# A change to a kernel

A Trainium2 kernel in Tile. Each change is traced through the code before it is run; then its result is given, and at the end why.

## The inputs

From the reference program:

~~~python
kernel_name = 'mk_xattn_seq_d1_seqx_r2_d3dc25'
_drawn_inputs = setup_inputs
def setup_inputs(seed: int=0):
    np.random.seed(seed)
    _w = jnp.asarray
    def _rec_inputs():
        import jax
        import jax.numpy as jnp
        _rk = jax.random.key(seed)
        x = -0.0003929 + 0.9999 * jax.random.normal(jax.random.fold_in(_rk, 1), (8, 512, 1024), jnp.float32)
        _lenS = 512 - jax.random.randint(jax.random.fold_in(_rk, 7), (8,), 0, max(1, 512 // 4) + 1, jnp.int32)
        _lenS2 = 512 - jax.random.randint(jax.random.fold_in(_rk, 8), (8,), 0, max(1, 512 // 4) + 1, jnp.int32)
        _ctx_2048P = jax.random.normal(jax.random.fold_in(_rk, 11), (8, 16, 1024), jnp.float32)
        _ctx_2048c = jax.random.dirichlet(jax.random.fold_in(_rk, 511), 0.3 * jnp.ones((16,), jnp.float32), (8, 512))
        _ctx_2048t = jnp.einsum('bsk,bkd->bsd', _ctx_2048c, _ctx_2048P)
        _ctx_2048t = _ctx_2048t * jax.lax.rsqrt(jnp.mean(jnp.square(_ctx_2048t)) + 1e-12) * 0.953939
        ctx_2048 = 2.81802e-05 + 1.00001 * (_ctx_2048t + 0.3 * jax.random.normal(jax.random.fold_in(_rk, 611), (8, 512, 1024), jnp.float32))
        return (x, ctx_2048)
    x, ctx_2048 = _rec_inputs()
    def _L0_xattn_setup():
        import jax, jax.numpy as jnp
        import numpy as np
        B, C1, C2, N = (8, 512, 512, 1024)
        D = C2 // 8
        key = jax.random.key(seed)
        ks = jax.random.split(key, 8)
        s1 = 1.0 / np.sqrt(C1)
        s2 = 1.0 / np.sqrt(C2)
        return {'x1': jax.random.normal(ks[0], (B, C1, N), jnp.float32), 'x2': jax.random.normal(ks[1], (B, C2, N), jnp.float32), 'Wq': jax.random.uniform(ks[2], (D, C1), jnp.float32, -s1, s1), 'bq': jax.random.uniform(ks[3], (D,), jnp.float32, -s1, s1), 'Wk': jax.random.uniform(ks[4], (D, C2), jnp.float32, -s2, s2), 'bk': jax.random.uniform(ks[5], (D,), jnp.float32, -s2, s2), 'Wv': jax.random.uniform(ks[6], (C1, C2), jnp.float32, -s2, s2), 'bv': jax.random.uniform(ks[7], (C1,), jnp.float32, -s2, s2)}
    _L0_xattn_all = _L0_xattn_setup()
    _L0_xattn_in = {k: v for k, v in _L0_xattn_all.items() if k in ('Wq', 'bq', 'Wk', 'bk', 'Wv', 'bv')}
    del _L0_xattn_all
    return {'x': x, 'ctx_2048': ctx_2048, 'L0_xattn_Wq': _L0_xattn_in['Wq'], 'L0_xattn_bq': _L0_xattn_in['bq'], 'L0_xattn_Wk': _L0_xattn_in['Wk'], 'L0_xattn_bk': _L0_xattn_in['bk'], 'L0_xattn_Wv': _L0_xattn_in['Wv'], 'L0_xattn_bv': _L0_xattn_in['bv']}
def setup_inputs(seed=0):
    import zlib
    import numpy as np
    out = dict(_drawn_inputs(seed))
    spreads = {}
    factors = {'L0_xattn_bq': 2.746, 'L0_xattn_bk': 8.0}
    for name, (base, spread) in spreads.items():
        noise = np.random.default_rng([zlib.crc32(name.encode()), seed]).standard_normal(out[name].shape)
        drawn = base * np.exp(spread * noise) if base else spread * noise
        out[name] = jnp.asarray(drawn.astype(out[name].dtype))
    for name, factor in factors.items():
        out[name] = (out[name] * factor).astype(out[name].dtype)
    return out
~~~

## The kernel

This version passes the check below. Parts that the changes do not touch are left out, as marked.

~~~python
from contextlib import ExitStack
import concourse.bass as bass
import concourse.tile as tile
from concourse import mybir
from concourse.bass import ts
from concourse.bass_isa import ReduceOp
from concourse._compat import with_exitstack
F32 = mybir.dt.float32
AF = mybir.ActivationFunctionType
ALU = mybir.AluOpType
@with_exitstack
def kernel_body(
# ... lines 13 to 22 left out
):
# ... lines 24 to 33 left out
    sb = ctx.enter_context(tc.tile_pool(name="sb", bufs=1))
# ... lines 35 to 75 left out
    class Batch:
        def __init__(self, b):
            self.b = b
            self.a, self.e, self.t, self.y, self.o = {}, {}, {}, {}, {}
            self.mx, self.top, self.den, self.few, self.rden, self.row = {}, {}, {}, {}, {}, {}
# ... lines 81 to 186 left out
    def highest(s, h, halves=True):
        if halves:
            fold_halves(s, h, ALU.max)
        s.top[h] = sb.tile([P, H], F32, tag="top", name=f"top_{s.b}_{h}", bufs=2)
        nc.gpsimd.partition_all_reduce(s.top[h], s.mx[h][:, 0, :], P, ReduceOp.max)
    def total(s, h):
        fold_halves(s, h, ALU.add)
        reduce_total(s, h)
# ... lines 195 to 220 left out
    def invert(s, h):
        few = s.few[h]
        s.row[h] = row = dram.tile([1, H], F32, tag="row", name=f"row_{s.b}_{h}")
        to = row.rearrange("o (p f) -> (o p) f", p=P)
        if h == 0 and s.b > 1:
            nc.vector.tensor_tensor(few[:, 0, :], few[:, 0, :], few[:, 1, :], ALU.add)
            to = row.rearrange("o (z p f) -> (o p) z f", z=2, p=D)
        nc.vector.reciprocal(few, few)
        nc.gpsimd.dma_start(to, few)
# ... lines 230 to 233 left out
    def shares(s, h):
        invert(s, h)
        spread(s, h)
    def first_exponentials(s, g, i):
        e = s.e[0][:, g, i, :]
        nc.vector.tensor_tensor(e, e, s.top[0], ALU.subtract)
        nc.scalar.activation(e, e, AF.Exp)
    def lower(s, h, i):
        e = s.e[h][:, :, i, :]
        top = s.top[h].unsqueeze(1).to_broadcast([P, 2, H])
        nc.vector.tensor_tensor(e, e, top, ALU.subtract)
    def turn_top(s):
        nc.scalar.mul(s.top[0], s.top[0], -1.0)
    def lower_late(s):
        top = s.top[0].unsqueeze(1).to_broadcast([P, 2, H])
        nc.gpsimd.dma_start(s.e[0][:, :, 3, :], top, accum_op=ALU.add)
    def copy_22(s, j):
        if j == 0:
            s.y["22"] = sb.tile([P, 2, H], F32, tag="y22", name=f"y22_{s.b}")
        nc.scalar.copy(s.y["22"][:, j, :], s.bank["a", j])
# ... lines 254 to 277 left out
    def copy_t4(s, parts=(0, 2)):
        if parts[0] == 0:
            s.t["T4"] = sb.tile([P, MH, H], F32, tag="eT4", name=f"eT4_{s.b}")
        t4 = s.t["T4"]
        for i in parts:
            nc.scalar.mul(t4[:, i : i + 2, :], s.t["21"][:, i : i + 2, :], -1.0)
# ... lines 284 to 350 left out
    HALVES = left, right = slice(0, H // 2), slice(H // 2, H)
# ... lines 352 to 362 left out
    def multiply(s, stage, i, left, right, n_k, hook=None, rows=range(2)):
# ... lines 364 to 369 left out
        for j in rows:
# ... lines 371 to 375 left out
            for k in range(n_k):
                nc.tensor.matmul(
                    ps,
                    left[ka][:, k, ts(j, P)],
                    right[kb][:, k, :],
# ... lines 381 to 485 left out
        of = {k: ps_s.tile([P, H], F32, tag="s", name=f"ps_i{i}{k}_{s.b}")[:, left] for k in ks}
# ... lines 487 to 499 left out
    def multiply_573(s):
# ... lines 501 to 506 left out
        v = sb.tile([P, H], F32, tag="top", name=f"vo73_{s.b}", bufs=2)
        v7, v3, copy = v[:, left], v[:, right], nc.scalar.copy
        u5 = s.tmp[5] = sb.tile([P, 2, H], F32, tag="u5", name=f"uo5_{s.b}")
        a0, a1, d0, d1 = ([x[:, left], x[:, right]] for x in (*a, *d))
# ... lines 511 to 530 left out
        for x in ORDER573:
# ... lines 532 to 546 left out
            elif x[0] == 4:
# ... lines 548 to 553 left out
                ps, j, n = ((a[0], 0, slice(0, H)), (last, 1, left), (a[1], 1, right))[part]
# ... lines 555 to 590 left out
    def multiply_all_573(s, hook):
# ... lines 592 to 594 left out
        v = sb.tile([P, H], F32, tag="top", name=f"vo73_{s.b}", bufs=2)
        v7, v3 = v[:, left], v[:, right]
# ... lines 597 to 599 left out
        inner_product(s, "o6", 3, a0[:, right], False)
# ... lines 601 to 606 left out
        steps = {
# ... lines 608 to 611 left out
            (7, 5): (chain, False, [c0[:, right], c1[:, right]]),
            (7, 4): (c1[:, left], False, []),
            (7, 3): (c0[:, right], False, []),
            (3, 6): (chain_3, False, [u3[:, 1, left]]),
            (3, 5): (chain_3, False, [u3[:, 0, right], u3[:, 1, right]]),
            (3, 2): (a0[:, left], False, []),
            (3, 3): (a0[:, right], False, []),
# ... lines 619 to 628 left out
                    copy(u5[:, j, :], ps)
                continue
            ps, opens, copies = steps[i, z]
            inner_product(s, f"o{i}", z, ps, opens, *copies)
            hook((i, z))
        def complete(b1, v):
            b = b1.rearrange("p (a n) -> p a n", a=2)
            nc.vector.tensor_tensor(b, b, v.unsqueeze(1).to_broadcast([P, 2, H // 2]), ALU.add)
        s.complete = lambda: complete(c1, v7), lambda: complete(u3[:, 1, :], v3)
    def multiply_57(s, hook):
        s.inner["o7"] = inner_w["o7"]
        on, fresh = o_bank(s, "a"), o_bank(s, "c")
        bank = [ps_a.tile([P, H], F32, tag=f"{fresh}{j}", name=f"ps_o{fresh}{j}_{s.b}_7") for j in range(2)]
        s.bank[fresh, 0], s.bank[fresh, 1] = b0, b1 = bank
        chain, third = inner_parts(s, "o7")
        if s.one:
            v = sb.tile([P, H], F32, tag="top", name=f"vo7_{s.b}", bufs=2)[:, left]
        else:
            v = sb.tile([P, 2, H], F32, tag="aI3", name=f"vo7_{s.b}")[:, 0, left]
        s.tmp[5] = sb.tile([P, 2, H], F32, tag="u5", name=f"uo5_{s.b}")
        def plain(i, j, *ks):
            ps, (ka, kb) = s.bank[on, j], (("S1", "T1"), ("S4", "22"))[i == 3]
            for k in ks:
                nc.tensor.matmul(
                    ps,
                    w[ka][:, k, ts(j, P)],
                    s.y[kb][:, k, :],
                    start=False,
                    stop=i == 3 and k == 1,
                    skip_group_check=True,
                )
            if i == 5 and 1 in ks:
                nc.scalar.copy(s.tmp[5][:, j, :], ps)
        plain(5, 0, 0, 1)
        inner_product(s, "o7", 1, chain, True, b0[:, left])
        inner_product(s, "o7", 7, third, True, v)
        hook(0)
        plain(5, 1, 0)
        inner_product(s, "o7", 6, chain, False, b1[:, left])
        hook(1)
        inner_product(s, "o7", 2, b0[:, left], False)
        plain(5, 1, 1)
        inner_product(s, "o7", 5, chain, False, b0[:, right])
        inner_product(s, "o7", 4, b1[:, left], False)
        nc.scalar.copy(b1[:, right], chain)
        plain(3, 0, 0)
        inner_product(s, "o7", 3, b0[:, right], False)
        plain(3, 0, 1)
        plain(3, 1, 0, 1)
        def complete():
            b = b1.rearrange("p (a n) -> p a n", a=2)
            nc.vector.tensor_tensor(b, b, v.unsqueeze(1).to_broadcast([P, 2, H // 2]), ALU.add)
        return complete
    def multiply_seeded(s, i, v_tag, hooks={}, bank=None):
        bank = bank or MULT[i][2]
        def fresh(j):
            s.bank[bank, j] = ps = ps_a.tile(
                [P, H], F32, tag=f"{bank}{j}", name=f"ps_y{bank}{j}_{s.b}_{i}"
            )
            return ps
        b0 = fresh(0)
        if s.six and i == 2:
            chain = ps_s.tile([P, H], F32, tag="s", name=f"ps_i{i}chain_{s.b}")[:, left]
            third = s.third
        else:
            chain, third = s.parts if s.six and i == 6 else inner_parts(s, i)
        if s.six and i == 1:
            s.third = third
            v = s.v1 = sb.tile([P, H // 2], F32, tag="v1", name=f"v1_{s.b}")
        elif v_tag == "top" or s.b == B - 1 and v_tag == "r":
            v = sb.tile([P, H], F32, tag="top", name=f"v{i}_{s.b}", bufs=2)[:, left]
        else:
            v = sb.tile([P, 2, H], F32, tag=v_tag, name=f"v{i}_{s.b}")[:, 0, left]
        seeded = s.six and i in (2, 6, 5)
        if seeded and i == 5:
            nc.scalar.copy(third, s.v6)
        def step(z, ps, opens, out=None, of=None):
            inner_product(s, i, z, ps, opens)
            if out is not None:
                nc.scalar.copy(out, of)
            if z in hooks:
                hooks[z]()
        step(1, chain, True, b0[:, left], chain)
        step(7, third, not seeded, v, third)
        if s.six and i == 6:
            s.v6 = v
        b1 = fresh(1)
        step(6, chain, False, b1[:, left], chain)
        step(2, b0[:, left], False)
        step(5, chain, False, b0[:, right], chain)
        step(4, b1[:, left], False, b1[:, right], chain)
        step(3, b0[:, right], False)
        def complete(b1=b1):
            b = b1.rearrange("p (a n) -> p a n", a=2)
            nc.vector.tensor_tensor(b, b, v.unsqueeze(1).to_broadcast([P, 2, H // 2]), ALU.add)
        return complete
    def begin_6(s):
        s.parts = inner_parts(s, 6)
        nc.scalar.copy(s.parts[1], s.v1)
    ORDER41 = (
        (4, 1), ("o1", 7), ("o1", 1), (4, 7), (4, 6), ("o1", 6), (4, 2),
        ("o1", 2), ("o1", 4), ("o1", 5), (4, 5), ("o1", 3), (4, 4), (4, 3),
    )
    ORDER41_6 = (
        (4, 1), (4, 7), (4, 6), (4, 2, 0), ("o1", 7), ("o1", 1), (4, 2, 1), (4, 5, 0),
        ("o1", 6), ("o1", 2), (4, 5, 1), ("o1", 4), ("o1", 5), (4, 4), ("o1", 3), (4, 3),
    )
    ORDER41_7 = (
        (4, 1), (4, 7), ("o1", 7), ("o1", 1), (4, 6), ("o1", 6), ("o1", 2),
        (4, 2), (4, 5), ("o1", 4), ("o1", 5), (4, 4), ("o1", 3), (4, 3),
    )
    ORDER41_3 = (
        *ORDER41[:-2], (4, 4), ("o6", 1), (4, 3), ("o6", 6), ("o6", 7), ("o6", 2), ("o6", 4), ("o6", 5),
    )
    def multiply_41(s, hook=None):
        s.inner["o1"] = inner_w["o1"]
        last = s.b == B - 1
        *inner, four0, four1 = (
            ps_s.tile([P, H], F32, tag="s", name=f"ps_i4{k}_{s.b}")
            for k in (() if last else ("third", "chain") if s.three else ("chain", "third")) + ("b0", "b1")
        )
        if s.three:
            inner.reverse()
            s.inner["o6"] = inner_w["o6"]
        to, grow = "ac" if last else "ca"
        c, a = (
            [ps_a.tile([P, H], F32, tag=f"{k}{j}", name=f"ps_o{k}{j}_{s.b}_1") for j in range(2)] for k in (to, grow)
        )
        a0, a1 = ([x[:, left], x[:, right]] for x in a)
        for j in range(2):
            s.bank["four", j], s.bank[to, j], s.bank[grow, j] = (four0, four1)[j], c[j], a[j]
        if last:
            v = sb.tile([P, H], F32, tag="top", name=f"v41_{s.b}", bufs=2)
        else:
            v = sb.tile([P, 2, H], F32, tag="r", name=f"v41_{s.b}")[:, 0]
        v4, v1, copy = v[:, left], v[:, right], nc.scalar.copy
        c0, c1, f0, f1 = ([x[:, left], x[:, right]] for x in (*c, four0, four1))
        if last:
            chain = f0[1]
            steps = {
                (4, 1): (chain, True, []),
                (4, 7): (f0[0], False, [(v4, f0[0]), (f0[0], chain)]),
                (4, 5): (chain, False, [(f1[1], chain)]),
                (4, 4): (f1[0], False, []),
            }
        else:
            chain, third = inner[0][:, left], inner[1][:, left]
            if s.six:
                nc.scalar.mul(third, s.v6, -1.0)
            steps = {
                (4, 1): (chain, True, [(f0[0], chain)]),
                (4, 7): (third, not s.six, [(v4, third)]),
                (4, 5): (chain, False, [(f0[1], chain)]),
                (4, 4): (f1[0], False, [(f1[1], chain)]),
            }
        steps |= {
            (4, 6): (chain, False, [(f1[0], chain)]),
            (4, 2): (f0[0], False, []),
            (4, 3): (f0[1], False, []),
            ("o1", 7): (c1[1], True, []),
            ("o1", 1): (c1[0], False, [(c0[0], c1[0]), (v1, c1[1])]),
            ("o1", 6): (c1[0], False, [(c1[1], c1[0])]),
            ("o1", 2): (c0[0], False, []),
            ("o1", 4): (c1[0], False, []),
            ("o1", 5): (c1[1], False, [(c0[1], c1[1])]),
            ("o1", 3): (c0[1], False, []),
        }
        def complete(b1, v):
            b = b1.rearrange("p (a n) -> p a n", a=2)
            nc.vector.tensor_tensor(b, b, v.unsqueeze(1).to_broadcast([P, 2, H // 2]), ALU.add)
        steps |= {
            ("o6", 2): (a0[0], False, []),
            ("o6", 4): (a1[0], False, []),
            ("o6", 3): (a0[1], False, []),
        }
# ... lines 804 to 918 left out
        if hook is None and k in ("12", "22"):
# ... lines 920 to 928 left out
    def finish(s):
        for j, n in ((0, slice(0, H)), (1, right)):
# ... lines 931 to 936 left out
        s.mx[h] = sb.tile([P, 2, H], F32, tag="eT2", name=f"sum_{s.b}_{h}")
        nc.scalar.copy(s.mx[h], s.e[h][:, :, 0, :])
    def sums(s, h):
        for i in range(1, MH):
            fold(s, h, i, "sum", ALU.add)
        total(s, h)
# ... lines 943 to 967 left out
    def head(s):
# ... lines 969 to 992 left out
        tiles = range(CT)
        head_queries(s, x1_sb, 0, slice(0, H), "c1")(*tiles)
        head_keys(s, left, "c0")(*tiles)
        more_keys = head_keys(s, right, "a0")
# ... lines 997 to 1004 left out
        copies[1]()
        more_queries = [head_queries(s, x1_sb, 1, n) for n in HALVES]
        more_queries[0](0, 1)
        for i, bank in ((2, "a"), (3, "c")):
            copy = scores(s, 0, i, bank)
            for g in range(2):
                nc.vector.tensor_tensor(f[:, 0, :], f[:, 0, :], copy.ps[g], ALU.max)
            if i == 2:
                copy()
        copy(0)
        nc.vector.tensor_copy(s.e[0][:, 1, 3, :], copy.ps[1])
        highest(s, 0, halves=False)
        sum_a(s, "S1")
        more_queries[0](2, 3)
        more_queries[1](*tiles)
        load_x(states[1], x1)
        s.a["S3"] = sb.tile([P, MH, C // 2], F32, tag="a21", name=f"aS3_{s.b}", bufs=2)
        nc.scalar.mul(s.a["S3"], s.a["21"], -1.0)
        add_11(s, "S3")
        copies = [scores(s, 1, 0, parts=(left,)), scores(s, 1, 1, "c", parts=(left,))]
        for copy in copies:
            copy.score(right)
        copies.append(scores(s, 1, 2))
        copies.pop(0)()
        copies.append(scores(s, 1, 3))
        for g in range(2):
            for i in range(MH):
                first_exponentials(s, g, i)
        for copy in copies:
            copy()
        fold(s, 0, 1, "sum", ALU.add)
        fold(s, 0, 2, "sum", ALU.add)
        fold(s, 1, 1, "max", ALU.max)
    def head_second(s, n):
        fold(s, 1, 2, "max", ALU.max)
        value_sums("S1", "S2")
        fold(s, 1, 3, "max", ALU.max)
        evict = queries(n)
        load_x(n, x2)
        evict()
        highest(s, 1)
        sum_a(s, "S2")
        value_sums("S3")
        for i in range(MH - 1):
            exponentials(s, 1, i)
    def scores_and(n, h, i_bank, bank, project):
        for i in range(MH):
            if n.b == B - 1 and h == 0 and i == 3:
                scores(n, h, i, "a")()
            else:
                scores(n, h, i, bank if i == i_bank else None)()
        return project()
    def nothing():
        pass
    def period(s, n, nn, nnn):
        late = s.b >= 1
        five = late and n is not None
        def first(i, rows=range(2)):
            multiply(s, "y", i, s.a, s.t, MH, rows=rows)
        def second(i):
            if i == 1:
                multiply_o1(s)
            else:
                multiply(s, "o", i, w, s.y, 2)
        def next_queries():
            evict = queries(nn, None if s.six else "c0")
            load_x(nn, x2)
            if late:
                return evict
            evict()
        def next_keys():
            keys(nn)
            if nnn:
                load_x(nnn, x1)
        def scores_0(*sums):
            then = scores_and(n, 0, 1 + s.six, "c", next_queries if nn else nothing)
            if s.six:
                add_t4(s)
                copy_u6(s, 0)
                copy_u6(s, 1)
# ... lines 1085 to 1090 stand in the diff
                sums_7, = sums
                if nn is None:
                    next(sums_7)
                weave(sums_7, folds(n, 0, "max", ALU.max))
                highest(n, 0)
            return then
        def while_11(j):
            if five and j == 0 and nn:
                exponential(n, 0, 3)
        def while_57(j):
            if nn:
                exponential(n, 1, j)
            elif j == 0:
                exponential(n, 0, 3)
            else:
                exponential(n, 1, 0)
        def while_41(x):
            if x == ("o1", 6):
                exponential(n, 0, 2)
                copy_yt4(s, 0)
            elif x == ("o1", 5):
                copy_yt4(s, 1)
        def while_573(x):
            i = {(7, 1): 0, (3, 6): 1, (3, 5): 2}.get(x)
            if i is not None:
                exponential(n, 1, i)
                if i == 0:
                    open_t(n)
                elif i == 1:
                    sum_t3(n, 0)
                else:
                    exponential(n, 1, 3)
                    early_s2()
        def early_s2():
            negate(n, "S2")
            add_11(n, "S2")
        if not s.t:
            open_t(s)
        if s.b == 0:
            multiply(s, "y", 1, s.a, s.t, MH)
            head_second(s, n)
            half_sums(s, slice(0, 1), "T1", "T2")
            half_sums(s, slice(1, 2), "T1", "T2")
            exponentials(s, 1, MH - 1)
            half_sums(s, slice(2, 3), "T1", "T2")
            copied_s4(s)
            add_s4(s)
            copy_t4(s)
            half_sums(s, slice(3, 4), "T1", "T2")
            fold(s, 0, 3, "sum", ALU.add)
            weave(left_stream(s, 5, s.a["S1"], "i2"))
            first(2)
            total(s, 0)
            evict_y(s, "11")
            more_keys = keys_parts(n)
            more_keys(0, 1, 2, 3)
            load_x(nn, x1)
            load_a(n, "11")
            parts_6(s, 0)
            parts_6(s, 2)
            sum_e(s, "T3")
            weave(right_stream(s, 5, s.t["T1"], "y21", "u5"))
            total_1(s)
            add_t4(s)
            load_a(n, "21", "22")
            scores_0()
            shares(s, 0)
            weave(left_stream(s, 7, s.a["S3"], "yT4"), right_stream(s, 7, s.t["T3"], "yT1", "yT2"))
            complete_5 = multiply_seeded(s, 5, "r")
            value_sums("S4")
            weave(left_stream(s, 3, s.a["S4"], "aI3"), right_stream(s, 3, s.t["22"], "eT1"))
            complete_5()
            complete_7 = multiply_seeded(s, 7, "y12")
            fold(n, 0, 1, "max", ALU.max)
            complete_7()
            copy_7(s, 0)
            fold(n, 0, 2, "max", ALU.max)
            fold(n, 0, 3, "max", ALU.max)
            highest(n, 0)
            shares(s, 1)
            complete_3 = multiply_seeded(s, 3, "r", {7: lambda: copy_7(s, 1)}, "c")
            join_67(s)
            evict_y(s, "22")
            weave(left_values("o7", "21"))
            lower(n, 0, 0)
            lower(n, 0, 1)
            complete_3()
            evict_t3(s)
            weave(left_stream(s, 4, s.a["22"], "a12"), right_stream(s, 4, s.t["T4"], "eT2"))
            scale_y(s, "11", "T3", "22")
        else:
            complete_1 = multiply_seeded(s, 1, "y11", {
                2: lambda: exponential(s, 1, 3) if s.b == 1 else None,
                4: lambda: copied_s4(s),
                6: lambda: begin_t1(s, 2) if (s.six or s.lent) and s.b > 2 else None,
            })
            early = s.b > 1 and n is not None
            if not s.six:
                complete_1()
            sum_e(s, *(("T2 of T3",) if s.six and s.b > 1 or s.lent else ("T2",) if early else ("T1", "T2")))
            if s.six and s.b > 1 or s.lent:
                end_t1(s)
            sums_5 = (
                left_stream(s, 5, s.a["S1"], "i2"),
                right_stream(s, 5, s.t["T1"], *(("aI3", "y21") if s.six else ("yT1", "yT2") if s.lent else ("y21", "u1"))),
            )
            sums_7 = right_stream(s, 7, s.t["T3"], *(("y21", "u1") if s.lent else ("yT1", "yT2")))
            if s.lent:
                sums_5, sums_7 = (sums_5[0], sums_7), sums_5[1]
            if not early:
                sum_t3(s, 0)
                if n:
                    sum_t3(s, 2)
                else:
                    t3 = s.t["T3"][:, 2:4, :]
                    nc.vector.tensor_tensor(t3, t3, s.t["22"][:, 2:4, :], ALU.add)
            if s.six:
                add_s4(s)
# ... lines 1209 to 1220 stand in the diff
                    weave(sums_5[0])
                weave(*sums_5)
            if n is None:
                invert(s, 0)
                spread(s, 0)
                weave(left_stream(s, 7, s.a["S3"], "yT4"))
            complete_2 = multiply_seeded(
                s, 2, "yT1" if s.six else "y22", {
                    7: lambda: begin_6(s) if s.six else None, 5: lambda: copy_u1(s, 0), 4: lambda: copy_u1(s, 1)
                }
            )
            if n is None:
                copy_t4(s)
                add_t4(s)
                inner_left(s, 4, s.a["22"], "a12")
            if s.b > 1:
                total_1(s)
            complete_2()
            evict_y(s, "11")
            if early:
                invert(s, 0)
            if s.six:
                copy_t4(s, (0,))
                multiply_seeded(s, 6, "top", {6: lambda: copy_t4(s, (2,))})
            else:
                if n:
                    copy_t4(s)
                    add_t4(s)
                first(6)
            if s.six:
                weave(left_stream(s, 7, s.a["S3"], "yT4"), sums_7)
                if s.b == 1:
                    total_1(s)
            else:
                if n:
                    weave(left_stream(s, 7, s.a["S3"], "yT4"))
            if n:
                if nn is None:
                    spread(s, 0)
                evict_q = scores_0(*(sums_5 if s.six else (sums_7,)))
                if nn:
                    spread(s, 0)
            if n is None:
                weave(sums_7, left_stream(s, 3, s.a["S4"], "aI3"))
            if s.six:
                complete_7 = multiply_seeded(s, 7, "y12", {6: evict_q})
            else:
                complete_5 = multiply_seeded(s, 5, "top", {6: evict_q} if five and nn else {}, "a")
            if n and nn is None:
                weave(left_stream(s, 3, s.a["S4"], "aI3"))
            if not s.six:
                complete_5()
            if s.b > 1 and not s.six:
                shares(s, 1)
            if n is None:
                for leave in s.leave:
                    leave()
            if n:
                sums_3 = right_stream(s, 3, s.t["22"], "eT2" if s.six else "eT1")
                if s.six:
                    weave(left_stream(s, 3, s.a["S4"], "a12"))
                    if s.b > 1:
                        spread(s, 1)
                    else:
                        shares(s, 1)
                    complete_7()
                    weave(sums_3)
                else:
                    next(sums_3)
                    if s.b == 1:
                        shares(s, 1)
                    weave(*([left_stream(s, 3, s.a["S4"], "aI3")] if nn else []), sums_3)
                lower(n, 0, 0)
            else:
                inner_right(s, 3, s.t["22"], "eT1")
            hooks = {}
            if s.six:
                lower(n, 0, 1)
# ... lines 1299 to 1305 stand in the diff
                hooks[7] = lambda: copy_7(s, 1)
                copy_7(s, 0)
            if n:
                hooks |= {6: lambda: exponential(n, 0, 0), 4: lambda: exponential(n, 0, 1)}
            if n and not s.six:
                lower(n, 0, 1)
            if n and nn is None:
                scale_y(s, "11")
                inner_right(s, "o1", s.y["11"], "i2")
            complete_3 = multiply_seeded(s, 3, "r", hooks, "c")
            if s.six:
                lower(n, 0, 2)
                turn_top(n)
                nc.gpsimd.dma_start(s.y["22"], s.tmp[6], accum_op=ALU.add)
                lower_late(n)
            if n is None:
                scale_y(s, "11")
                inner_right(s, "o1", s.y["11"], "i2")
            if n is None:
                right_4 = right_stream(s, 4, s.t["T4"], "eT2")
                next(right_4)
            if not s.six:
                join_67(s)
                evict_y(s, "22")
            if n is None:
                weave(right_4)
            if n:
                weave(left_stream(s, 4, s.a["22"], "aI3" if s.six else "a12"), right_stream(s, 4, s.t["T4"], "eT1" if s.six else "eT2"))
            if s.three:
                scale_y(s, "11")
                inner_right(s, "o1", s.y["11"], "i2")
            complete_3()
            evict_t3(s)
        if n:
            if s.b:
                load_a(n, "11")
            if nn is None:
                load_x(n, x1)
            if nn:
                scores_and(n, 1, 2, "a", nothing)
            else:
                scores(n, 1, 0)()
                scores(n, 1, 1)()
                third = scores(n, 1, 2, "a")
                third(0)
                scores(n, 1, 3)()
                third(1)
            if s.b == 0:
                exponential(n, 0, 0)
            if nn:
                if s.b:
                    begin_s1(n)
                    end_s1(n)
                next_keys()
        if five and nn is None:
            scale_y(s, "T3")
            fold(n, 1, 1, "max", ALU.max)
            sum_y(s, "T2")
            fold(n, 1, 2, "max", ALU.max)
        elif s.three:
            scale_y(s, "T3")
            fold(n, 1, 1, "max", ALU.max)
            sum_y(s, "T2")
            fold(n, 1, 2, "max", ALU.max)
            fold(n, 1, 3, "max", ALU.max)
            inner_right(s, "o6", s.y["T2"], sb.tile([P, 4, 1, H // 2], F32, tag="u5", name=f"eIo6_{s.b}"))
            both = sb.tile([P, 2, 4, 1, H // 2], F32, tag="eT2", name=f"eIo37_{s.b}")
            inner_right(s, "o7", s.y["T3"], both[:, 1])
            scale_y(s, "22")
        elif five:
            scale_y(s, "11")
            weave(
                right_stream(s, "o1", s.y["11"], "i2"),
                in_turn(singly(lambda: scale_y(s, "T3")), folds(n, 1, "max", ALU.max, 2)),
            )
            sum_y(s, "T2")
            fold(n, 1, 2, "max", ALU.max)
        else:
            if late:
                scale_y(s, "T3", "22")
# ... lines 1386 to 1388 left out
        hooks = {}
        if s.b == 0:
            hooks = {6: lambda: exponential(n, 0, 1)}
# ... lines 1392 to 1414 left out
        else:
            complete_4 = multiply_seeded(s, 4, "r", hooks)
# ... lines 1417 to 1484 left out
                    singly(lambda: lower(n, 1, 2), lambda: lower(n, 1, 3) if nn else sum_y(s, "T4")),
                )
        if n is None:
            inner_right(s, "o3", s.y["22"], "eT2")
            multiply_573(s)
        elif s.three:
            weave(products)
            complete_7, complete_3 = s.complete
        elif late:
            complete_7 = multiply_57(s, while_57)
            if five:
                if nn is None:
                    exponential(n, 1, 1)
                exponential(n, 1, 2)
                if nn:
                    exponential(n, 1, 3)
                early_s2()
        else:
            complete_7 = multiply_57(s, lambda j: early_s2() if j else None)
            add_11(n, "S3")
            exponentials(n, 1, 0)
        if n is None:
            pass
        elif s.three:
            sums_2 = left_stream(n, 2, n.a["12"], "aI3")
            sums_n1 = right_stream(n, 1, n.e[0][:, 0], "yT2", "yT1")
            for stream in (sums_2, sums_n1, sums_2, sums_n1):
                next(stream)
        elif late:
            if s.six:
                sums_n1 = right_stream(n, 1, n.e[0][:, 0], "yT2", "yT1")
                next(sums_n1)
            complete_7()
        else:
            complete_7()
        if n:
            leave = evict_o(s, "22", between=complete_7 if s.three else None)
            if nn is None:
                lower(n, 1, 3)
        if five:
            if not s.three:
                open_t(n)
            if nn:
                if not n.six and not n.lent:
                    sum_e(n, "T1")
                if not s.three:
                    sum_t3(n, 0)
                sum_t3(n, 2)
                if n.six or n.lent:
                    begin_t1(n, 0)
                    if not s.three:
                        begin_t1(n, 2)
        if five and not n.six:
            leave()
        if s.b == 0:
            exponentials(n, 1, 1)
            exponentials(n, 1, 2)
        if n:
            if s.three:
                weave(sums_2)
                complete_3()
                weave(sums_n1)
                last = evict_o(s, "12")
                weave(right_stream(n, 2, n.e[0][:, 1], "eT4"))
            else:
                weave(
                    in_turn(
                        sums_n1 if s.six else right_stream(n, 1, n.e[0][:, 0], "yT1", "yT2"),
                        singly(*([lambda: lower(n, 1, 3)] if s.b == 0 else [])),
                        right_stream(n, 2, n.e[0][:, 1], "eT4"),
                    ),
                    left_stream(n, 2, n.a["12"], "aI3"),
                )
                last = evict_o(s, "12")
                if nn is None:
                    exponential(n, 1, 3)
            if five:
                negate(n, "S3")
                add_11(n, "S3")
            n.leave = [last, leave] if n.six and five else [last] if five else [leave, last]
# ... lines 1565 to 1572 stand in the diff
    inner_w = {}
    states = [Batch(b) for b in range(B)] + [None, None, None]
    with tc.manual_schedule():
        head(states[0])
        for b in range(B):
            period(*states[b : b + 4])
_OUT = (8, 512, 1024)
def kernel(x, ctx_2048, L0_xattn_Wq, L0_xattn_bq, L0_xattn_Wk, L0_xattn_bk, L0_xattn_Wv, L0_xattn_bv):
    import numpy as _np
    import concourse.bacc as _bacc
    import concourse.tile as _tile
    from concourse.bass_utils import run_bass_kernel_spmd as _run
    w = _np.stack([_np.asarray(L0_xattn_Wq), _np.asarray(L0_xattn_Wk)]).reshape(2, 64, 4, 128).transpose(3, 0, 2, 1)
    w = w.reshape(128, 2, 256)
    bqk = _np.stack([_np.asarray(L0_xattn_bq), _np.asarray(L0_xattn_bk)] * 2).reshape(2, 2, 64).transpose(0, 2, 1)
    bqk = bqk.reshape(128, 2, 1)
    bv = _np.asarray(L0_xattn_bv).reshape(2, 2, 128).transpose(2, 0, 1)
    laid = {
        "x1": _np.asarray(x),
        "x2": _np.asarray(ctx_2048),
        "x2T": _np.asarray(ctx_2048).reshape(8, 2, 256, 2, 4, 128).transpose(0, 1, 3, 5, 4, 2),
        "x1h": _np.asarray(x)[0, :, :512],
        "x2h": _np.asarray(ctx_2048)[0].reshape(512, 2, 2, 256).transpose(2, 0, 1, 3).reshape(2, 512, 512),
        "wqk": _np.concatenate([w, bqk, bv, _np.zeros((128, 2, 13), _np.float32)], axis=2).transpose(1, 0, 2),
        "wvT": _np.asarray(L0_xattn_Wv).reshape(2, 256, 2, 2, 128).transpose(0, 2, 4, 3, 1),
    }
    nc = _bacc.Bacc("TRN2", target_bir_lowering=False, num_devices=1)
    arrays, args = {}, []
    for name, a in laid.items():
        a = _np.ascontiguousarray(a)
        arrays[f"in_{name}_dram"] = a
        args.append(nc.dram_tensor(f"in_{name}_dram", a.shape, mybir.dt.from_np(a.dtype), kind="ExternalInput").ap())
    args.append(nc.dram_tensor("out_0_dram", _OUT, F32, kind="ExternalOutput").ap())
    with _tile.TileContext(nc) as tc:
        kernel_body(tc, *args)
    r = _run(nc, [arrays], core_ids=[0])
    return r.results[0]["out_0_dram"]
~~~

## The check

Each version is built for the chip and then run in the instruction-level simulator with its race detector on. The run must end, and the outputs must be finite and agree with the reference within bounds. A version can fail by a data race, a semaphore race, a deadlock, NaN or inf, wrong values, a read of memory that it has not written, or a refusal by the build. The simulator fills memory that was never written with NaN and refuses most reads of bytes that still belong to an earlier tile. Tile gives a tile its slot at its first write; tiles of one tag take their slots in the order in which the code first writes them, while other ready work may be reordered; a deadlock over slots is found when the kernel is built.

## Change 1, to the kernel above

~~~diff
--- before.py
+++ after.py
@@ -1085,6 +1085,8 @@
                 nc.gpsimd.dma_start(s.tmp[6], s.tmp[1], accum_op=ALU.add)
                 early = [lambda: None] * 3 + [lambda: invert(s, 1)] if s.b > 1 else []
                 values = [left_values(*x) for x in (("o1", "11"), ("o3", "S4"), ("o6", "S2")) if s.b == 1]
+                if s.b == 1:
+                    invert(s, 0)
                 weave(folds(n, 0, "max", ALU.max), *sums, singly(*early), in_turn(*values))
                 highest(n, 0)
             elif s.b:
@@ -1209,12 +1211,12 @@
             if n:
                 for leave in s.leave:
                     leave()
-            if n and not early:
-                invert(s, 0)
             if s.b > 1 and not s.six:
                 add_s4(s)
             if s.six:
                 weave(left_stream(s, 6, s.a["S2"], "i2"), right_stream(s, 6, s.t["T2"], "yT2", "y21"))
+                if s.b == 1:
+                    total(s, 0)
             else:
                 if n and nn is None:
                     next(sums_5[1])
@@ -1299,7 +1301,7 @@
                 complete_5 = multiply_seeded(s, 5, "yT4", {7: lambda: copy_7(s, 0), 6: lambda: copy_7(s, 1)}, "a")
                 nc.gpsimd.dma_start(s.tmp[6], s.tmp[7], accum_op=ALU.add)
                 complete_5()
-                hooks |= {1: lambda: copy_22(s, 0), 7: lambda: copy_22(s, 1)}
+                hooks |= dict(zip((1, 7) if s.b > 1 else (7, 2), (lambda: copy_22(s, 0), lambda: copy_22(s, 1))))
             else:
                 complete_7 = multiply_seeded(s, 7, "y12")
                 complete_7()
@@ -1565,8 +1567,6 @@
             second(4)
             if five:
                 total_0(n)
-            else:
-                total(n, 0)
             evict_o(s, "21")
         else:
             finish(s)
~~~

### Trace

1. The hunks, in order.
 - `scores_0`: adds `invert(s, 0)` for `s.b == 1`, before the weave. It touches `few[0]` and a DRAM tile of tag `row`.
 - Period, late branch: the earlier `invert(s, 0)` goes, and `total(s, 0)` is added after the product-6 weave for `s.b == 1`. It touches `mx[0]` and what `reduce_total` writes.
 - Hooks: for `s.b == 1`, `copy_22` moves from steps (1, 7) to (7, 2) of product 3. It touches bank a and `y22`.
 - Period end: `total(n, 0)` goes from the branch where `five` is false.

2. Which batches does the removed total serve? The branch sits under `if n`, and `five = late and n is not None`. Its else therefore runs only for `s.b == 0`, where n is batch 1. Batches 2 to 7 keep `total_0(n)`. Batch 0 keeps `total(s, 0)` in its own first period. The new call covers exactly batch 1, provided `s.six` is true there. The definition of `six` is left out. The passing code has `if s.six: ... if s.b == 1: total_1(s)` and, inside `scores_0` under six, value streams only for `s.b == 1`, so those lines are written for a six batch 1. One total remains per batch.

3. Which inverts were removed? `n and not early` with `early = s.b > 1 and n is not None` is true only at b = 1. Batches 2 to 6 still meet `if early: invert(s, 0)`, and batch 7 has its `n is None` call. At b = 1 the new call runs inside `scores_0`, and `if nn: spread(s, 0)` follows it; nn is batch 3. `s.row[0]` is thus assigned and written before `spread`. `invert` selects the plain layout since `s.b > 1` is false, matching the `few` of `reduce_total`, as for batch 0.

4. New order at b = 1: `total(0)`, product 2, product 6, `total_1`, `invert(0)`, `spread(0)`, then `shares(s, 1)`. Does `few[1]` need the slot of an unread `few[0]`? Period 0 runs `total(s, 0)`, `total_1(s)`, `scores_0()`, `shares(s, 0)`, `shares(s, 1)`. Both totals are live before the first inversion there too, so the slots for `few` carry two halves. The `row` order is 0 then 1, with `spread(0)` between, as in period 0.

5. Does any reader of the shares of half 0 precede the new `spread`? `spread` did not move. The removed invert only fed DRAM. `evict_y(s, "11")` after product 2 already stood before `spread`.

6. Can `mx[0]` be overwritten before the late total? `fold_halves` reads the sums finished in period 0. After the old place come `evict_o`, the seeded product 1, `sum_e(s, "T1", "T2")`, `sum_t3`, `add_s4` and the product-6 weave. The attribute `s.mx[0]` of batch 1 is not reassigned in the printed part; `folds(n, 0, ...)` belongs to batch 2 and is later, as is `total_1`. The slot is the harder question. One printed sum tile has tag `"eT2"`, and a T2 operand may share that tag. If batch 1's half-0 sum lived there, the T2 write would wait on a release that the later total must give: a slot deadlock. The function of that line, the tag in `fold` and the tags in `sum_e` are left out, so this stays open rather than shown. Head does hold `sum` of half 0 while `fold(s, 1, 1, "max", ...)` opens another tile, so those two tiles tolerate such overlap.

7. Tag `top`, two slots. Between the old and new place of the total, printed lines write no `top` tile: product 1 uses `v1` or `y11`, and product 6 with `"top"` comes after. If `reduce_total` uses `top`, the write order is unchanged.

8. Hooks by hand at b = 1: the zip gives {7: copy j=0, 2: copy j=1}. The later `|= {6: ..., 4: ...}` replaces neither. Steps run 1, 7, 6, 2, 5, 4, 3, so j=0 allocates `y22` first and j=1 fills it next. Product 3 uses bank c, so bank a keeps product 5. `complete_5()` precedes both copies. The accumulating DMA into `s.y["22"]` follows the whole product, after both writes. ScalarE reading PSUM and writing SBUF is legal by the Trainium skill's PSUM page. For s.b > 1 the pair stays (1, 7).

9. Engines: the moved `reciprocal` is VectorE on SBUF and its DMA is on the GpSimd queue; Tile orders it behind the tile it reads. It follows the `tmp[6]` accumulate on that queue with no shared bytes.

10. Weighing. The riskiest new access is the late read of `mx[0]`, whose slot tag is not fully printed; the write orders that are printed leave it intact. `few` closes by period 0's order, and `y22` by the step order. No fault follows from printed lines, so the forecast is a pass, with a slot deadlock as the main remainder.

Verdict before the run: it passes the check (chance of passing: 70 in 100).

### Result

The version deadlocked.

~~~text
DeadlockException: Deadlock detected!
Tile eT2_1_799 (needed by I-829, InstTensorTensor from kernel.py::271) is waiting for a slot of tag 'eT2' of pool 'sb' (bufs=1); all of that tag's slots are held by sum_1_0_661.
Tile x_3_in_x2_dram_963 (needed by I-964, InstDMACopy from kernel.py::90) is waiting for a slot of tag 'x' of pool 'sb' (bufs=1); all of that tag's slots are held by x_3_in_x1_dram_626.
If the tiles on a line above must be live at the same time, raise bufs= for their tag or give some of them another tag.
  line 1606, in kernel: with _tile.TileContext(nc) as tc:
~~~

## Trying a fix

Step 6 named this slot deadlock but left it open. sum_1_0_661 fills the only eT2 slot; eT2_1_799, at I-829, likely in sum_e, waits for it. The moved total(s, 0) comes later. It must precede sum_e. The x line likely follows from the first.

~~~diff
--- before.py
+++ after.py
@@ -1190,4 +1190,6 @@
             if not s.six:
                 complete_1()
+            if s.b == 1:
+                total(s, 0)
             sum_e(s, *(("T2 of T3",) if s.six and s.b > 1 or s.lent else ("T2",) if early else ("T1", "T2")))
             if s.six and s.b > 1 or s.lent:
@@ -1216,6 +1218,4 @@
             if s.six:
                 weave(left_stream(s, 6, s.a["S2"], "i2"), right_stream(s, 6, s.t["T2"], "yT2", "y21"))
-                if s.b == 1:
-                    total(s, 0)
             else:
                 if n and nn is None:
~~~

The total of batch 1 now reads its sum before sum_e opens T2, so the eT2 slot can be released, while the total still stays in the late branch, after product 1. The order total(0), total_1, invert(0) is unchanged. The remaining risks are a T2 write hidden in open_t, a PSUM slot that reduce_total needs while s.third is live, and a fault in the moved inversion or hooks. Adjacent tile numbers suggest that product 1 lies before I-829. Chance of passing: 80 in 100.

The patched version passed the check.

The run confirms that reading the sum before `sum_e` cures the fault; the patched version was not run on a chip. The total stays in period 1, but its place after the product-6 `weave` is given up. Period 0's end, where the passing kernel has it, would also put the read ahead of the T2 write; that place was not run with the rest of the change. That `sum_e` or `open_t` writes T2 was a guess at left-out lines. "Adjacent tile numbers" is false: 799 numbers a tile and 829 an instruction, 30 apart.

## Why change 1 failed

A tag with `bufs=1` hands its slot on only after the last use of the tile that holds it. Tile gives the slot at the first write, and here the last read of `sum_1_0_661` was placed behind the first write of `eT2_1_799`. The message shows that this read did not overtake the waiting write. Before the change, `total(n, 0)` at the end of period 0 read the sum before any T2 write of period 1.

On a chip. The build stops while the instructions are being ordered, so no program exists and nothing reaches a chip.

The trace in hindsight. Step 6 asked the right question, whether batch 1's sum shares tag `eT2` with a T2 operand, and then called the matter open. The sum's side was printed: the name `sum_{s.b}_{h}` with `tag="eT2"` fits half 0. The T side had a printed pattern: `copy_t4` makes T4 as `tag="eT4", name=f"eT4_{s.b}"`, which points to `eT2` for T2. With `sum_e(s, "T1", "T2")` ahead of the new total, the cycle was a strong inference.

Step 6 also leaned on the head, where a half-1 maximum is folded while a half-0 sum lives. That says nothing of the sum against T2. Step 10 then said that the slot tag was not fully printed, although the sum tile's `tag="eT2"` is, and left the deadlock as a remainder although it was the most concrete suspicion in the trace. Step 2 counted one total per batch correctly, but the count does not test the total's position. The patched version keeps the moved inversion and the new hooks, and it passed with them.

To carry over. When the last reader of a tile in a `bufs=1` tag is moved later, list every first write to that tag between the old and the new place, using tile names and tag patterns where a body is not printed. One such write that is ordered ahead of the reader is a slot deadlock.
